# A change to a kernel

A Trainium2 kernel in raw Bass. Each change is traced through the code before it is run; then its result is given, and at the end why.

## The inputs

From the reference program:

~~~python
kernel_name = 'mk_audio_tower_d1_tok_audfeat512_r4_3cecf3'
~~~

The reference program's inputs, by name, type and shape:

~~~text
x: float32 [64, 750, 32]
L0_tok_W: float32 [128, 512]
L0_tok_b: float32 [128]
L0_attn_Wq: float32 [128, 128]
L0_attn_bq: float32 [128]
L0_attn_Wk: float32 [128, 128]
L0_attn_bk: float32 [128]
L0_attn_Wv: float32 [128, 128]
L0_attn_bv: float32 [128]
L0_attn_Wo: float32 [128, 128]
L0_attn_bo: float32 [128]
L0_ffn_W_q: float32 [128, 1024]
L0_ffn_keys: float32 [8, 64, 2, 64]
L0_ffn_down_embed: float32 [16384, 128]
L0_ffn_up_embed: float32 [16384, 128]
~~~

## The kernel

This version passes the check below. Parts that the changes do not touch are left out, as marked.

~~~python
from contextlib import ExitStack
import concourse.bass as bass
from concourse import mybir
F32 = mybir.dt.float32
ALU = mybir.AluOpType
ACT = mybir.ActivationFunctionType
AX_X = mybir.AxisListType.X
BATCH, SEQ, FEAT = 64, 750, 32
PATCH, STRIDE = 16, 8
DM = 128
NP = (SEQ - PATCH) // STRIDE + 1
NSEG = NP + 1
NCH = PATCH * FEAT // 128
HEADS, DK = 8, 16
KEYS, DKEY, TOPK = 64, 64, 16
EPS = 1e-5
GB = 4
NG = BATCH // GB
COLS = GB * NP
TILES = 3
T0 = [0, 128, COLS - 128]
SKIP = [0, 0, 2 * 128 - (COLS - 128)]
def staircase(k):
    row = [k // (i + 1) for i in range(k)]
# ... lines 25 to 34 left out
PAIRS = [i * TOPK + j for i in range(TOPK) for j in range(TOPK // (i + 1))]
NSIM = 2 * HEADS * KEYS
SIMW = NSIM + NC
SCH = 3
CW = SIMW // SCH
TAKEN = -2.0 ** 126
C_TOK, C_ATT, C_ID, C_CEN, C_DOWN = 0, 512, 1024, 1152, 1280
C_COL = C_DOWN + NC
C_END = C_COL + 7
COL_B, COL_BQ, COL_BK, COL_BV, COL_BO, COL_ME, COL_MO = range(7)
def wait(eng, sem, value):
    if not (isinstance(value, int) and value <= 0):
        eng.wait_ge(sem, value)
def build(nc, x, wpack, qkpack, up, out):
    out_rows = out.rearrange("b p d -> (b p) d")
    with ExitStack() as ctx:
        def sb(name, shape):
            return ctx.enter_context(nc.sbuf_tensor(name, shape, F32))
        def bank(name):
            return ctx.enter_context(nc.psum_tensor(name, [128, 512], F32))
        def sem(name):
            return ctx.enter_context(nc.semaphore(name))
        w_tok = sb("w_tok", [128, NCH, DM])
        w_att = sb("w_att", [128, 4, DM])
        ident = sb("ident", [128, 128])
# ... lines 60 to 90 left out
        h2T = [sb(f"h2T{i}", [128, COLS]) for i in range(2)]
# ... lines 92 to 94 left out
        rstd2 = sb("rstd2", [128, TILES])
        xn2 = sb("xn2", [128, TILES, DM])
        xn2T = sb("xn2T", [128, TILES, 128])
        h2R = sb("h2R", [128, COLS])
        sims = sb("sims", [128, TILES, SIMW])
        best = sb("best", [128, TILES, 2, HEADS, TOPK])
        cand = sb("cand", [128, TILES, HEADS, NC])
# ... lines 102 to 120 left out
        out_sb = sb("out_sb", [128, TILES, DM])
        W0, W1, S0, S1, PT, CT, F0, F1 = [bank(f"ps{i}") for i in range(8)]
        S = [S0, S1]
        FB = [F0, F1]
# ... lines 125 to 141 left out
        q_ready, k_ready, v_ready = sem("q_ready"), sem("k_ready"), sem("v_ready")
# ... lines 143 to 155 left out
        h2_ps, h2T_ready = sem("h2_ps"), sem("h2T_ready")
        hc2_ps, hc2_ready = sem("hc2_ps"), sem("hc2_ready")
        ln2 = sem("ln2")
        xn2_ready = sem("xn2_ready")
        xn2T_ps, xn2T_ready = sem("xn2T_ps"), sem("xn2T_ready")
        sim_ps, sim_ready = sem("sim_ps"), sem("sim_ready")
        best_done = sem("best_done")
        cand_ready = sem("cand_ready")
        top_done = sem("top_done")
        gel_ready = sem("gel_ready")
        h2R_ready = sem("h2R_ready")
        shifted_ready = sem("shifted_ready")
        weights_exp = sem("weights_exp")
        den_ready, rden_ready = sem("den_ready"), sem("rden_ready")
# ... lines 170 to 172 left out
        out_ps, out_ready = sem("out_ps"), sem("out_ready")
        stored = [sem(f"stored{t}") for t in range(TILES)]
        N_FIRST, N_FFN = 16 * 5, 16 * 3
        FIRST, LAST = 6, NG - 2
        def steps(step):
            for g in range(-1, FIRST):
                step(g, g)
            with step.engine.Fori(FIRST, LAST - 1, 2) as g:
                step(g, FIRST)
                step(g + 1, FIRST + 1)
            for g in range(LAST, NG + 4):
                step(g, g)
        def has(group):
            return 0 <= group < NG
        def late_parts(group):
            return [(t, range(t, t + 1)) for t in range(TILES)] if group == NG - 1 else [(0, range(TILES))]
        def own_wait(eng, passed):
            eng.sem_inc(passed, 1)
        block = ctx.enter_context(nc.Block())
        @block.sync
        def _(sp):
            sp.dma_start(w_tok[:], wpack[:, C_TOK:C_ATT].rearrange("p (c d) -> p c d", c=NCH)).then_inc(first_loaded, 16)
            sp.dma_start(xT[:], x[0]).then_inc(x_loaded, 16)
            sp.dma_start(cols[:], wpack[:, C_COL:C_END]).then_inc(first_loaded, 16)
            sp.dma_start(center[:], wpack[:, C_CEN:C_DOWN]).then_inc(first_loaded, 16)
            sp.dma_start(ident[:], wpack[:, C_ID:C_CEN]).then_inc(first_loaded, 16)
            sp.dma_start(w_att[:], wpack[:, C_ATT:C_ID].rearrange("p (c d) -> p c d", c=4)).then_inc(first_loaded, 16)
            sp.dma_start(w_sim[:, NSIM:SIMW], wpack[:, C_DOWN:C_COL]).then_inc(ffn_loaded, 16)
            sp.dma_start(qk[:], qkpack).then_inc(ffn_loaded, 16)
            sp.wait_ge(filled, 1)
            sp.dma_start(w_up[0:NC, :], up).then_inc(ffn_loaded, 16)
            def step(g, G):
                if has(G + 2):
                    sp.wait_ge(tok_ps, g + 2)
                    sp.dma_start(xT[:], x[g + 2]).then_inc(x_loaded, 16)
                if has(G - 3):
                    for n, tiles in late_parts(G - 3):
                        sp.wait_ge(out_ready, g - 3 + n + 1)
                        for t in tiles:
                            row = COLS * (g - 3) + T0[t] + SKIP[t]
                            sp.dma_start(out_rows[bass.ds(row, 128 - SKIP[t]), :],
                                         out_sb[SKIP[t]:128, t, :]).then_inc(stored[t], 16)
            step.engine = sp
            steps(step)
            for t in range(TILES):
                sp.wait_ge(stored[t], 16 * NG)
        @block.tensor
        def _(pe):
            mm, tr = nc.tensor.matmul, nc.tensor.transpose
            def front_tok(g):
                pe.wait_ge(x_loaded, 16 * (g + 1))
                wait(pe, v_ready, g)
                wait(pe, out_ready, g - 4)
                for c in range(NCH):
                    last = mm(W0[:, 0:COLS], w_tok[:, c, :], xT[:, :, c % 2, c // 2:c // 2 + NP],
                              start=(c == 0), stop=(c == NCH - 1))
                last.then_inc(tok_ps, 1)
            def front_center(g, G):
                pe.wait_ge(hT_ready, g + 1)
                for b in range(GB):
                    last = mm(W0[0:NP, b * DM:(b + 1) * DM], hT[G % 2][:, b * NP:(b + 1) * NP], center[:],
                              start=True, stop=True)
                last.then_inc(hc_ps, 1)
            def front_xnT(g):
                pe.wait_ge(xn_ready, g + 1)
                for b in range(GB):
                    last = tr(W0[:, b * NP:(b + 1) * NP], xn[:, b, :], ident[0:NP, 0:NP])
                last.then_inc(xnT_ps, 1)
            def front_q(g):
                pe.wait_ge(xnT_ready, g + 1)
                mm(W0[:, 0:COLS], w_att[:, 0, :], xnT[:], start=True, stop=True).then_inc(q_ps, 1)
            def front_k(g):
                wait(pe, hc2_ready, g - 1)
                mm(W1[:, 0:COLS], w_att[:, 1, :], xnT[:], start=True, stop=True).then_inc(k_ps, 1)
            def front_v(g):
                pe.wait_ge(q_ready, g + 1)
                for b in range(GB):
                    last = mm(W0[0:NP, b * DM:(b + 1) * DM], xnT[:, b * NP:(b + 1) * NP],
                              w_att[:, 2, :], start=True, stop=True)
                last.then_inc(v_ps, 1)
            def scores(g, G, n):
                pair, strip = n // 4, n % 4
                if n == 0:
                    pe.wait_ge(q_ready, g + 1)
                    pe.wait_ge(k_ready, g + 1)
                wait(pe, exp_ready, 8 * g + n - 1)
                r = 32 * strip
                for j in range(4):
                    b, q = 2 * pair + j // 2, (q_even, q_odd)[j % 2][G % 2]
                    last = mm(S[n % 2][0:NP, j * NP:(j + 1) * NP], q[r:r + 32, b * NP:(b + 1) * NP],
                              kT[G % 2][r:r + 32, b * NP:(b + 1) * NP], start=True, stop=True)
                last.then_inc(s_ps, 1)
# ... lines 265 to 270 left out
            def values(g, G, n):
                pair, strip = n // 4, n % 4
                pe.wait_ge(pT_ready, 8 * g + n + 1)
                if n == 0:
                    pe.wait_ge(v_ready, g + 1)
                if n % 4 == 0:
                    wait(pe, cu_ready, 2 * g + n // 4)
# ... lines 278 to 280 left out
                    last = mm(CT[32 * (h % 4):32 * (h % 4) + 32, at:at + NP],
                              vx[G % 2][:, 2 * pair + b, h, :], probsT[n % 2][:, j, :], start=True, stop=True)
                last.then_inc(pv_ps, 1)
            def ctx_back(g, pair):
                pe.wait_ge(cu_ready, 2 * g + pair + 1)
                if pair == 0:
                    wait(pe, xn2T_ready, g)
                else:
                    pe.wait_ge(ctx_copied, 2 * g + 1)
                for i in range(4):
                    last = tr(W1[0:NP, i * 128:(i + 1) * 128], cu[:, pair, i * NP:(i + 1) * NP], ident[:])
                last.then_inc(cuT_ps, 1)
            def tail_ctxT(g):
                pe.wait_ge(ctx_ready, 2 * g + 2)
                for b in range(GB):
                    last = tr(W1[:, b * NP:(b + 1) * NP], ctx_tok[:, b, :], ident[0:NP, 0:NP])
                last.then_inc(ctxT_ps, 1)
            def tail_h2(g):
                pe.wait_ge(ctxT_ready, g + 1)
                pe.wait_ge(hR_ready, g + 1)
                mm(W1[:, 0:COLS], w_att[:, 3, :], ctxT[:], start=True, stop=False)
                mm(W1[:, 0:COLS], ident[:], hR[:], start=False, stop=True).then_inc(h2_ps, 1)
            def tail_center(g, G):
                pe.wait_ge(h2T_ready, g + 1)
                for t in range(TILES):
                    last = mm(W1[:, t * 128:(t + 1) * 128], h2T[G % 2][:, T0[t]:T0[t] + 128], center[:],
                              start=True, stop=True)
                last.then_inc(hc2_ps, 1)
            def tail_xn2T(g, G):
                pe.wait_ge(xn2_ready, g + 1)
                if has(G + 2):
                    pe.wait_ge(k_ready, g + 3)
                for t in range(TILES):
                    last = tr(W1[:, t * 128:(t + 1) * 128], xn2[:, t, :], ident[:])
                last.then_inc(xn2T_ps, 1)
            def sim(f, fG, t, k):
                c = SCH * t + k
                if c == 0:
                    pe.wait_ge(xn2T_ready, f + 1)
                    if fG == 0:
                        pe.wait_ge(wsim_ready, 3)
                wait(pe, sim_ready, 9 * f + c - 1)
                mm(FB[(fG + c) % 2][:, 0:CW], xn2T[:, t, :], w_sim[:, k * CW:(k + 1) * CW],
                   start=True, stop=True).then_inc(sim_ps, 1)
            def late_uT(e, G, n, tiles):
                pe.wait_ge(u_ready, e + n + 1)
                if has(G + 4):
                    pe.wait_ge(v_ready, e + 5)
                wait(pe, out_ready, e + n)
                for t in tiles:
                    last = tr(W0[:, t * 128:(t + 1) * 128], u[:, t, :], ident[:])
                last.then_inc(uT_ps, 1)
            def late_out(e, n, tiles):
                pe.wait_ge(uT_ready, e + n + 1)
                pe.wait_ge(h2R_ready, e + 1)
                for t in tiles:
                    at = W0[:, t * DM:(t + 1) * DM]
                    mm(at, uT[:, t, :], w_up[:], start=True, stop=False)
                    last = mm(at, h2R[:, T0[t]:T0[t] + 128], ident[:], start=False, stop=True)
                last.then_inc(out_ps, 1)
            def fold_keys():
                pe.wait_ge(ffn_loaded, N_FFN)
                for i in range(2 * HEADS):
                    last = mm(FB[i // HEADS][:, (i % HEADS) * KEYS:(i % HEADS + 1) * KEYS],
                              qk[:, i * DM:(i + 1) * DM],
                              qk[:, 2 * HEADS * DM + i * KEYS:2 * HEADS * DM + (i + 1) * KEYS],
                              start=True, stop=True)
                    if i % HEADS == HEADS - 1:
                        last.then_inc(wsim_ps, 1)
            pe.wait_ge(first_loaded, N_FIRST)
            mm(CT[:, 0:1], w_att[:, 3, :], cols[:, COL_BV:COL_BV + 1], start=True, stop=True).then_inc(bo_ps, 1)
            pe.wait_ge(filled, 5)
            def step(g, G):
                slot = [[] for _ in range(8)]
                if has(G + 1):
                    slot[0].append(lambda: front_tok(g + 1))
                if has(G - 2):
                    for i, (t, k) in zip((0, 0, 1, 2, 3, 4), [(t, k) for t in (1, 2) for k in range(SCH)]):
                        slot[i].append(lambda t=t, k=k: sim(g - 2, G - 2, t, k))
                if has(G - 1):
                    slot[0].append(lambda: ctx_back(g - 1, 1))
                    slot[1].append(lambda: tail_ctxT(g - 1))
                    slot[2].append(lambda: tail_h2(g - 1))
                    slot[3].append(lambda: tail_center(g - 1, G - 1))
                if has(G + 1):
                    slot[1].append(lambda: front_center(g + 1, G + 1))
                    slot[3].append(lambda: front_xnT(g + 1))
                    slot[4].append(lambda: front_q(g + 1))
                    slot[4].append(lambda: front_k(g + 1))
                    slot[5].append(lambda: front_v(g + 1))
                if has(G):
                    slot[6].append(lambda: ctx_back(g, 0))
                if has(G - 1):
                    slot[5].append(lambda: tail_xn2T(g - 1, G - 1))
                    for i, k in zip((6, 6, 7), range(SCH)):
                        slot[i].append(lambda k=k: sim(g - 1, G - 1, 0, k))
                if has(G - 3):
                    for n, tiles in late_parts(G - 3):
                        slot[6 + min(n, 1)].append(lambda n=n, tiles=tiles: late_uT(g - 3, G - 3, n, tiles))
                        slot[7].append(lambda n=n, tiles=tiles: late_out(g - 3, n, tiles))
                for n in range(8):
                    if n < 6 and has(G):
                        scores(g, G, n + 2)
                    if n >= 6 and has(G + 1):
                        scores(g + 1, G + 1, n - 6)
                    if has(G):
                        probs_T(g, n)
                    if n >= 1 and has(G):
                        values(g, G, n - 1)
                    if n == 0 and has(G - 1):
                        values(g - 1, G - 1, 7)
                    for part in slot[n]:
                        part()
                    if n == 2 and G == -1:
                        fold_keys()
# ... lines 396 to 398 left out
        def _(act):
            run = nc.scalar.activation
            def bias(i):
                return cols[:, i:i + 1]
            def front_hT(g, G):
                act.wait_ge(tok_ps, g + 1)
                wait(act, hR_ready, g - 1)
                run(hT[G % 2][:], W0[:, 0:COLS], ACT.Identity, bias=bias(COL_B)).then_inc(hT_ready, 1)
            def front_hc(g):
                act.wait_ge(hc_ps, g + 1)
# ... lines 409 to 412 left out
                last.then_inc(hc_ready, 1)
            def save_h(g, G):
                act.wait_ge(hT_ready, g + 1)
                wait(act, h2_ps, g)
                run(hR[:], hT[G % 2][:], ACT.Copy).then_inc(hR_ready, 1)
            def save_h2(e, G):
                act.wait_ge(h2T_ready, e + 1)
                wait(act, out_ps, e)
                run(h2R[:], h2T[G % 2][:], ACT.Copy).then_inc(h2R_ready, 1)
            def front_xnT(g):
                act.wait_ge(xnT_ps, g + 1)
                run(xnT[:], W0[:, 0:COLS], ACT.Copy).then_inc(xnT_ready, 1)
            def front_q(g, G):
                act.wait_ge(q_ps, g + 1)
                run(q_even[G % 2][:], W0[:, 0:COLS], ACT.Identity, bias=bq_even[:], scale=bias(COL_ME))
                run(q_odd[G % 2][:], W0[:, 0:COLS], ACT.Identity, bias=bq_odd[:], scale=bias(COL_MO)).then_inc(q_ready, 1)
            def front_k(g, G):
                act.wait_ge(k_ps, g + 1)
                run(kT[G % 2][:], W1[:, 0:COLS], ACT.Identity, bias=bias(COL_BK)).then_inc(k_ready, 1)
            def front_v(g, G):
                act.wait_ge(v_ps, g + 1)
                run(vx[G % 2][:, :, :, 0:DK], W0[0:NP, :].rearrange("p (b h d) -> p b h d", b=GB, h=HEADS),
                    ACT.Copy).then_inc(v_ready, 1)
            def exps(g, n):
                act.wait_ge(max_ready, 8 * g + n + 1)
                wait(act, pT_ps, 8 * g + n - 1)
                for j in range(4):
                    last = run(probs[n % 2][:, j, :], S[n % 2][0:NP, j * NP:(j + 1) * NP], ACT.Exp,
                               bias=negm[:, n, j:j + 1])
                last.then_inc(exp_ready, 1)
            def copy_pT(g, n):
                act.wait_ge(pT_ps, 8 * g + n + 1)
                wait(act, pv_ps, 8 * g + n - 1)
                run(probsT[n % 2][:], PT[0:NP, 0:COLS].rearrange("p (j q) -> p j q", j=4),
                    ACT.Copy).then_inc(pT_ready, 1)
            def copy_cu(g, pair):
                act.wait_ge(pv_ps, 8 * g + 4 * pair + 4)
                run(cu[:, pair, :], CT[:, 0:COLS], ACT.Copy).then_inc(cu_ready, 1)
            def copy_ctx(g, pair):
                act.wait_ge(cuT_ps, 2 * g + pair + 1)
                wait(act, ctx_ready, 2 * g + pair)
                run(ctx_raw[:], W1[0:NP, :].rearrange("p (i c) -> p i c", c=32), ACT.Copy).then_inc(ctx_copied, 1)
            def tail_ctxT(g):
                act.wait_ge(ctxT_ps, g + 1)
                run(ctxT[:], W1[:, 0:COLS], ACT.Copy).then_inc(ctxT_ready, 1)
            def tail_h2(g, G):
                act.wait_ge(h2_ps, g + 1)
                wait(act, h2R_ready, g - 1)
                run(h2T[G % 2][:], W1[:, 0:COLS], ACT.Identity, bias=bo_all[:]).then_inc(h2T_ready, 1)
            def tail_hc(g):
                act.wait_ge(hc2_ps, g + 1)
                run(hc2[:], W1[:, 0:TILES * DM].rearrange("p (t d) -> p t d", t=TILES), ACT.Copy)
                for t in range(TILES):
                    last = run(junk[:, 1, t, :], W1[:, t * DM:(t + 1) * DM], ACT.Square, accum_out=ss2[:, t:t + 1])
                last.then_inc(hc2_ready, 1)
            def tail_xn2T(g):
                act.wait_ge(xn2T_ps, g + 1)
                run(xn2T[:], W1[:, 0:TILES * 128].rearrange("p (t d) -> p t d", t=TILES),
                    ACT.Copy).then_inc(xn2T_ready, 1)
            def copy_sim(f, fG, t, k):
                c = SCH * t + k
                act.wait_ge(sim_ps, 9 * f + c + 1)
                if k == 0:
                    wait(act, best_done, 18 * (f - 1) + 6 * t + 6)
                if c == 2:
                    wait(act, gel_ready, f)
                run(sims[:, t, k * CW:(k + 1) * CW], FB[(fG + c) % 2][:, 0:CW], ACT.Copy).then_inc(sim_ready, 1)
            def gelu(f):
                act.wait_ge(sim_ready, 9 * f + 9)
                wait(act, u_ready, f)
                run(gel[:], sims[:, :, NSIM:SIMW], ACT.Gelu).then_inc(gel_ready, 1)
            def late_exp(e, t):
                act.wait_ge(shifted_ready, TILES * e + t + 1)
                wait(act, u_ready, e)
# ... lines 487 to 489 left out
            def late_uT(e, n, tiles):
                act.wait_ge(uT_ps, e + n + 1)
                run(uT[:, tiles[0]:tiles[-1] + 1, :],
                    W0[:, tiles[0] * 128:(tiles[-1] + 1) * 128].rearrange("p (t d) -> p t d", d=128),
                    ACT.Copy).then_inc(uT_ready, 1)
            def late_out(e, n, tiles):
                act.wait_ge(out_ps, e + n + 1)
                for t in tiles:
                    wait(act, stored[t], 16 * e)
                run(out_sb[:, tiles[0]:tiles[-1] + 1, :],
                    W0[:, tiles[0] * DM:(tiles[-1] + 1) * DM].rearrange("p (t d) -> p t d", d=DM),
                    ACT.Copy).then_inc(out_ready, 1)
            def copy_wsim():
                for i in range(2):
                    act.wait_ge(wsim_ps, i + 1)
                    run(w_sim[:, i * 512:(i + 1) * 512], FB[i][:], ACT.Copy).then_inc(wsim_ready, 1)
            act.wait_ge(bo_ps, 1)
            run(bo_all[:], CT[:, 0:1], ACT.Identity, bias=bias(COL_BO)).then_inc(wsim_ready, 1)
            act.wait_ge(filled, 5)
            def step(g, G):
                slot = [[] for _ in range(8)]
                def put(i, part, *args):
                    slot[i].append(lambda: part(*args))
                if has(G - 4) and G - 4 < NG - 1:
                    put(0, late_out, g - 4, 0, range(TILES))
                if has(G - 2):
                    put(0, copy_sim, g - 2, G - 2, 0, 2)
                if has(G - 3):
                    put(0, save_h2, g - 3, G - 3)
                    if G - 3 < NG - 1:
                        put(0, late_exp, g - 3, 0)
                if has(G - 1):
                    put(0, copy_cu, g - 1, 1)
                if has(G + 1):
                    put(1, front_hT, g + 1, G + 1)
                if has(G - 1):
                    put(1, copy_ctx, g - 1, 1)
                if has(G - 2):
                    put(1, copy_sim, g - 2, G - 2, 1, 0)
                    put(1, copy_sim, g - 2, G - 2, 1, 1)
                if has(G - 3) and G - 3 < NG - 1:
                    put(1, late_exp, g - 3, 1)
                if has(G - 1):
                    put(2, tail_ctxT, g - 1)
                if has(G + 1):
                    put(2, front_hc, g + 1)
                if has(G - 2):
                    put(2, copy_sim, g - 2, G - 2, 1, 2)
                if has(G - 1):
                    put(3, tail_h2, g - 1, G - 1)
                if has(G - 2):
                    put(3, copy_sim, g - 2, G - 2, 2, 0)
                if has(G - 3):
                    put(3, late_exp, g - 3, 2)
                if has(G):
                    put(3, save_h, g, G)
                if has(G + 1):
                    put(4, front_xnT, g + 1)
                if has(G - 1):
                    put(4, tail_hc, g - 1)
                if has(G - 2):
                    put(4, copy_sim, g - 2, G - 2, 2, 1)
                if has(G + 1):
                    put(5, front_q, g + 1, G + 1)
                    put(5, front_k, g + 1, G + 1)
                if has(G):
                    put(5, copy_cu, g, 0)
                if has(G - 2):
                    put(5, copy_sim, g - 2, G - 2, 2, 2)
                if has(G + 1):
                    put(6, front_v, g + 1, G + 1)
                if has(G - 1):
                    put(6, tail_xn2T, g - 1)
                if has(G - 3):
                    for n, tiles in late_parts(G - 3):
                        put(7, late_uT, g - 3, n, tiles)
                        if G - 3 == NG - 1:
                            put(7, late_out, g - 3, n, tiles)
                if has(G):
                    put(7, copy_ctx, g, 0)
                if has(G - 1):
                    put(7, copy_sim, g - 1, G - 1, 0, 0)
                    put(7, copy_sim, g - 1, G - 1, 0, 1)
                if has(G - 2):
                    put(7, gelu, g - 2)
                if G - 2 == NG - 1:
                    for t in range(TILES - 1):
                        put(7, late_exp, g - 2, t)
                for n in range(8):
                    if has(G):
                        exps(g, n)
# ... lines 581 to 591 left out
        def _(dve):
            def first_topk(f, t, i):
                p, rnd = i % 2, i // 2
                base = 18 * f + 6 * t
# ... lines 596 to 642 left out
            def invert_den(e, n, tiles):
                dve.wait_ge(den_ready, e + n + 1)
                wait(dve, u_ready, e + n)
                at = slice(tiles[0], tiles[-1] + 1)
                dve.reciprocal(rden[:, at, :], den[:, at, :]).then_inc(rden_ready, 1)
            dve.memset(w_up[:], 0.0).then_inc(filled, 1)
            for v in vx:
# ... lines 650 to 659 left out
            dve.tensor_tensor(bq_odd[:], cols[:, COL_BQ:COL_BQ + 1], cols[:, COL_MO:COL_MO + 1],
                              ALU.mult).then_inc(filled, 1)
            def step(g, G):
                f, e = g - 2, g - 3
                work = []
                for what, has_it, group, t, k in (
                        (second_topk, has(G - 3), e, 2, 8), (first_topk, has(G - 2), f, 0, 6),
                        (first_topk, has(G - 2), f, 1, 6), (second_topk, has(G - 2), f, 0, 8),
                        (first_topk, has(G - 2), f, 2, 6), (second_topk, has(G - 2), f, 1, 8)):
                    for i in range(k):
                        work.append([lambda what=what, group=group, t=t, i=i: what(group, t, i)] if has_it else [])
                def put(i, part, *args):
                    work[i].append(lambda: part(*args))
                for i, n in zip((3, 9, 12, 16, 19, 26), range(2, 8)):
                    if has(G):
                        put(i, row_max, g, n)
                for i, n in zip((30, 35), range(2)):
                    if has(G + 1):
                        put(i, row_max, g + 1, n)
                if has(G - 3):
                    for n, tiles in late_parts(G - 3)[-2:]:
                        put((0, 3, -1)[n] if G - 3 == NG - 1 else 18, invert_den, e, n, tiles)
                if G - 2 == NG - 1:
                    put(31, invert_den, f, *late_parts(G - 2)[0])
                if has(G - 1):
                    put(7, invert_sums, g - 1, 1)
                if has(G):
                    put(34, invert_sums, g, 0)
                for parts in work:
                    for part in parts:
                        part()
# ... lines 691 to 693 left out
        def _(pool):
            tt, ts = nc.gpsimd.tensor_tensor, nc.gpsimd.tensor_scalar
            def layernorm(ready, chain, done, g, squares, v, r, src, dst, n):
# ... lines 697 to 702 left out
                tt(dst[:], src[:], r[:].unsqueeze(2).to_broadcast([v.shape[0], n, DM]), ALU.mult).then_inc(done, 1)
            def front_ln(g):
                layernorm(hc_ready, ln1, xn_ready, g, ss, var, rstd, hc, xn, GB)
            def tail_ln(g):
                layernorm(hc2_ready, ln2, xn2_ready, g, ss2, var2, rstd2, hc2, xn2, TILES)
            def sums(f, t):
                pool.wait_ge(best_done, 18 * f + 6 * t + 6)
                wait(pool, top_done, 24 * (f - 1) + 8 * t + 8)
                wait(pool, shifted_ready, TILES * (f - 1) + t + 1)
                for sums_of, starts, runs in ((cand8, ROW0_8, RUNS8), (cand, ROW0, RUNS)):
                    for i, n, w in runs:
                        dst = sums_of[:, t, :, starts[i]:starts[i] + n * w].rearrange("p h (n w) -> p h n w", n=n)
                        sx = best[:, t, 0, :, i:i + n].unsqueeze(3).to_broadcast([128, HEADS, n, w])
                        sy = best[:, t, 1, :, 0:w].unsqueeze(2).to_broadcast([128, HEADS, n, w])
                        last = tt(dst, sx, sy, ALU.add)
                last.then_inc(cand_ready, 1)
            def shift(e, t):
                pool.wait_ge(top_done, 24 * e + 8 * t + 8)
                wait(pool, weights_exp, TILES * e)
                tt(shifted[:, t, 0:HEADS * NC].rearrange("p (h c) -> p h c", h=HEADS), cand[:, t, :, :],
                   top[:, t, :, 0:1].to_broadcast([128, HEADS, NC]), ALU.subtract)
                tt(shifted[:, t, HEADS * NC:].rearrange("p (h c) -> p h c", h=HEADS), top[:, t, :, :],
                   top[:, t, :, 0:1].to_broadcast([128, HEADS, TOPK]), ALU.subtract).then_inc(shifted_ready, 1)
            def normalise(g, pair):
                pool.wait_ge(rl_ready, 2 * g + pair + 1)
                if pair == 0:
                    wait(pool, ctxT_ps, g)
                dst = ctx_tok[:, 2 * pair:2 * pair + 2, :].rearrange("p b (h d) -> p (b h) d", d=DK)
                tt(dst, ctx_raw[:, :, 0:DK], rl[:].unsqueeze(2).to_broadcast([NP, 16, DK]),
                   ALU.mult).then_inc(ctx_ready, 1)
            def denominators(e, n, tiles):
                at, base = slice(tiles[0], tiles[-1] + 1), 3 * (e + n)
                pool.wait_ge(weights_exp, TILES * e + tiles[-1] + 1)
                src = expd[:, at, HEADS * NC:].rearrange("p t (h k) -> p t h k", h=HEADS)
                tt(den8[:, at], src[:, :, :, 0:8], src[:, :, :, 8:16], ALU.add).then_inc(den_chain, 1)
                pool.wait_ge(den_chain, base + 1)
                tt(den4[:, at], den8[:, at, :, 0:4], den8[:, at, :, 4:8], ALU.add).then_inc(den_chain, 1)
                pool.wait_ge(den_chain, base + 2)
                tt(den2[:, at], den4[:, at, :, 0:2], den4[:, at, :, 2:4], ALU.add).then_inc(den_chain, 1)
                pool.wait_ge(den_chain, base + 3)
                tt(den[:, at, :], den2[:, at, :, 0], den2[:, at, :, 1], ALU.add).then_inc(den_ready, 1)
            def weights(e, n, tiles):
                at, base, width = slice(tiles[0], tiles[-1] + 1), 5 * (e + n), [128, len(tiles), HEADS, NC]
                tt(wsel[:, at], expd[:, at, 0:HEADS * NC].rearrange("p t (h c) -> p t h c", h=HEADS),
                   taken[:, at], ALU.mult).then_inc(wchain, 1)
                pool.wait_ge(wchain, base + 1)
                pool.wait_ge(rden_ready, e + n + 1)
                tt(wnorm[:, at], wsel[:, at], rden[:, at, :].unsqueeze(3).to_broadcast(width),
                   ALU.mult).then_inc(wchain, 1)
            def weigh(e, n, tiles):
                at, base = slice(tiles[0], tiles[-1] + 1), 5 * (e + n)
                pool.wait_ge(wchain, base + 2)
                tt(wsum4[:, at], wnorm[:, at, 0:4], wnorm[:, at, 4:8], ALU.add).then_inc(wchain, 1)
                pool.wait_ge(wchain, base + 3)
                tt(wsum2[:, at], wsum4[:, at, 0:2], wsum4[:, at, 2:4], ALU.add).then_inc(wchain, 1)
                pool.wait_ge(wchain, base + 4)
                tt(wsum1[:, at], wsum2[:, at, 0], wsum2[:, at, 1], ALU.add).then_inc(wchain, 1)
                pool.wait_ge(wchain, base + 5)
                pool.wait_ge(gel_ready, e + 1)
                wait(pool, uT_ps, e + n)
                tt(u[:, at, 0:NC], wsum1[:, at], gel[:, at], ALU.mult).then_inc(u_ready, 1)
            def last_part(e, t):
                part = late_parts(NG - 1)[t]
                shift(e, t)
                denominators(e, *part)
                weights(e, *part)
                weigh(e, *part)
            pool.wait_ge(filled, 5)
            def step(g, G):
                f, e = g - 2, g - 3
                if G - 3 == NG - 1:
                    last_part(e, 2)
                    return
                late = (0, range(TILES))
                if has(G - 3):
                    shift(e, 0)
                    shift(e, 1)
                if has(G - 1):
                    normalise(g - 1, 1)
                if has(G - 3):
                    shift(e, 2)
                if has(G + 1):
                    front_ln(g + 1)
                if has(G - 2):
                    sums(f, 0)
                if has(G - 3):
                    denominators(e, *late)
                    weights(e, *late)
                if has(G - 1):
                    tail_ln(g - 1)
                if has(G - 2):
                    sums(f, 1)
                if has(G - 3):
                    weigh(e, *late)
                if has(G):
                    normalise(g, 0)
                if G - 2 == NG - 1:
                    last_part(f, 0)
                if has(G - 2):
                    sums(f, 2)
                if G - 2 == NG - 1:
                    last_part(f, 1)
            step.engine = pool
            steps(step)
def kernel(x, L0_tok_W, L0_tok_b, L0_attn_Wq, L0_attn_bq, L0_attn_Wk, L0_attn_bk, L0_attn_Wv, L0_attn_bv,
# ... lines 808 to 814 left out
    row = np.arange(128)
    even = (row // DK % 2 == 0).astype(np.float32) * DK ** -0.5
    odd = (row // DK % 2 == 1).astype(np.float32) * DK ** -0.5
    ident = np.eye(128, dtype=np.float32)
# ... lines 819 to 830 left out
    args = [nc.dram_tensor(name, a.shape, F32, kind="ExternalInput").ap() for name, a in arrays.items()]
    out = nc.dram_tensor("out_0_dram", (BATCH, NP, DM), F32, kind="ExternalOutput").ap()
# ... lines 833 to 836 left out
~~~

## The check

Each version is built for the chip and then run in the instruction-level simulator with its race detector on. The run must end, and the outputs must be finite and agree with the reference within bounds. A version can fail by a data race, a semaphore race, a deadlock, NaN or inf, wrong values, a read of memory that it has not written, or a refusal by the build. The simulator fills memory that was never written with NaN and refuses most reads of bytes that still belong to an earlier tile.

## Change 1, to the kernel above

~~~diff
--- before.py
+++ after.py
@@ -95,7 +95,6 @@
         rstd2 = sb("rstd2", [128, TILES])
         xn2 = sb("xn2", [128, TILES, DM])
         xn2T = sb("xn2T", [128, TILES, 128])
-        h2R = sb("h2R", [128, COLS])
         sims = sb("sims", [128, TILES, SIMW])
         best = sb("best", [128, TILES, 2, HEADS, TOPK])
         cand = sb("cand", [128, TILES, HEADS, NC])
@@ -163,7 +162,6 @@
         cand_ready = sem("cand_ready")
         top_done = sem("top_done")
         gel_ready = sem("gel_ready")
-        h2R_ready = sem("h2R_ready")
         shifted_ready = sem("shifted_ready")
         weights_exp = sem("weights_exp")
         den_ready, rden_ready = sem("den_ready"), sem("rden_ready")
@@ -180,7 +178,7 @@
             with step.engine.Fori(FIRST, LAST - 1, 2) as g:
                 step(g, FIRST)
                 step(g + 1, FIRST + 1)
-            for g in range(LAST, NG + 4):
+            for g in range(LAST, NG + 2):
                 step(g, g)
         def has(group):
             return 0 <= group < NG
@@ -201,17 +199,21 @@
             sp.dma_start(qk[:], qkpack).then_inc(ffn_loaded, 16)
             sp.wait_ge(filled, 1)
             sp.dma_start(w_up[0:NC, :], up).then_inc(ffn_loaded, 16)
+            def store(e, n, tiles):
+                sp.wait_ge(out_ready, e + n + 1)
+                for t in tiles:
+                    row = COLS * e + T0[t] + SKIP[t]
+                    sp.dma_start(out_rows[bass.ds(row, 128 - SKIP[t]), :],
+                                 out_sb[SKIP[t]:128, t, :]).then_inc(stored[t], 16)
             def step(g, G):
                 if has(G + 2):
                     sp.wait_ge(tok_ps, g + 2)
                     sp.dma_start(xT[:], x[g + 2]).then_inc(x_loaded, 16)
                 if has(G - 3):
-                    for n, tiles in late_parts(G - 3):
-                        sp.wait_ge(out_ready, g - 3 + n + 1)
-                        for t in tiles:
-                            row = COLS * (g - 3) + T0[t] + SKIP[t]
-                            sp.dma_start(out_rows[bass.ds(row, 128 - SKIP[t]), :],
-                                         out_sb[SKIP[t]:128, t, :]).then_inc(stored[t], 16)
+                    store(g - 3, 0, range(TILES))
+                if G - 2 == NG - 1:
+                    for n, tiles in late_parts(G - 2):
+                        store(g - 2, n, tiles)
             step.engine = sp
             steps(step)
             for t in range(TILES):
@@ -222,7 +224,7 @@
             def front_tok(g):
                 pe.wait_ge(x_loaded, 16 * (g + 1))
                 wait(pe, v_ready, g)
-                wait(pe, out_ready, g - 4)
+                wait(pe, out_ready, g - 3)
                 for c in range(NCH):
                     last = mm(W0[:, 0:COLS], w_tok[:, c, :], xT[:, :, c % 2, c // 2:c // 2 + NP],
                               start=(c == 0), stop=(c == NCH - 1))
@@ -242,7 +244,7 @@
                 pe.wait_ge(xnT_ready, g + 1)
                 mm(W0[:, 0:COLS], w_att[:, 0, :], xnT[:], start=True, stop=True).then_inc(q_ps, 1)
             def front_k(g):
-                wait(pe, hc2_ready, g - 1)
+                wait(pe, xn2T_ready, g - 1)
                 mm(W1[:, 0:COLS], w_att[:, 1, :], xnT[:], start=True, stop=True).then_inc(k_ps, 1)
             def front_v(g):
                 pe.wait_ge(q_ready, g + 1)
@@ -281,10 +283,12 @@
                     last = mm(CT[32 * (h % 4):32 * (h % 4) + 32, at:at + NP],
                               vx[G % 2][:, 2 * pair + b, h, :], probsT[n % 2][:, j, :], start=True, stop=True)
                 last.then_inc(pv_ps, 1)
-            def ctx_back(g, pair):
+            def ctx_back(g, G, pair):
                 pe.wait_ge(cu_ready, 2 * g + pair + 1)
                 if pair == 0:
                     wait(pe, xn2T_ready, g)
+                    if has(G + 1):
+                        pe.wait_ge(k_ready, g + 2)
                 else:
                     pe.wait_ge(ctx_copied, 2 * g + 1)
                 for i in range(4):
@@ -306,10 +310,8 @@
                     last = mm(W1[:, t * 128:(t + 1) * 128], h2T[G % 2][:, T0[t]:T0[t] + 128], center[:],
                               start=True, stop=True)
                 last.then_inc(hc2_ps, 1)
-            def tail_xn2T(g, G):
+            def tail_xn2T(g):
                 pe.wait_ge(xn2_ready, g + 1)
-                if has(G + 2):
-                    pe.wait_ge(k_ready, g + 3)
                 for t in range(TILES):
                     last = tr(W1[:, t * 128:(t + 1) * 128], xn2[:, t, :], ident[:])
                 last.then_inc(xn2T_ps, 1)
@@ -324,19 +326,18 @@
                    start=True, stop=True).then_inc(sim_ps, 1)
             def late_uT(e, G, n, tiles):
                 pe.wait_ge(u_ready, e + n + 1)
-                if has(G + 4):
-                    pe.wait_ge(v_ready, e + 5)
+                if has(G + 3):
+                    pe.wait_ge(v_ready, e + 4)
                 wait(pe, out_ready, e + n)
                 for t in tiles:
                     last = tr(W0[:, t * 128:(t + 1) * 128], u[:, t, :], ident[:])
                 last.then_inc(uT_ps, 1)
-            def late_out(e, n, tiles):
+            def late_out(e, G, n, tiles):
                 pe.wait_ge(uT_ready, e + n + 1)
-                pe.wait_ge(h2R_ready, e + 1)
                 for t in tiles:
                     at = W0[:, t * DM:(t + 1) * DM]
                     mm(at, uT[:, t, :], w_up[:], start=True, stop=False)
-                    last = mm(at, h2R[:, T0[t]:T0[t] + 128], ident[:], start=False, stop=True)
+                    last = mm(at, h2T[G % 2][:, T0[t]:T0[t] + 128], ident[:], start=False, stop=True)
                 last.then_inc(out_ps, 1)
             def fold_keys():
                 pe.wait_ge(ffn_loaded, N_FFN)
@@ -352,32 +353,33 @@
             pe.wait_ge(filled, 5)
             def step(g, G):
                 slot = [[] for _ in range(8)]
+                def put(i, part, *args):
+                    slot[i].append(lambda: part(*args))
+                if has(G - 3):
+                    put(0, late_out, g - 3, G - 3, 0, range(TILES))
+                if has(G - 1):
+                    put(0, ctx_back, g - 1, G - 1, 1)
+                    put(1, tail_ctxT, g - 1)
+                    put(1, tail_h2, g - 1)
+                    put(2, tail_center, g - 1, G - 1)
+                    put(3, tail_xn2T, g - 1)
+                    sim_slots = 3, 3, 4, 5, 5, 6, 6, 7, 7
+                    for i, (t, k) in zip(sim_slots, [(t, k) for t in range(TILES) for k in range(SCH)]):
+                        put(i, sim, g - 1, G - 1, t, k)
                 if has(G + 1):
-                    slot[0].append(lambda: front_tok(g + 1))
+                    put(0, front_tok, g + 1)
+                    put(1, front_center, g + 1, G + 1)
+                    put(3, front_xnT, g + 1)
+                    put(4, front_q, g + 1)
+                    put(4, front_k, g + 1)
+                    put(5, front_v, g + 1)
+                if has(G):
+                    put(6, ctx_back, g, G, 0)
                 if has(G - 2):
-                    for i, (t, k) in zip((0, 0, 1, 2, 3, 4), [(t, k) for t in (1, 2) for k in range(SCH)]):
-                        slot[i].append(lambda t=t, k=k: sim(g - 2, G - 2, t, k))
-                if has(G - 1):
-                    slot[0].append(lambda: ctx_back(g - 1, 1))
-                    slot[1].append(lambda: tail_ctxT(g - 1))
-                    slot[2].append(lambda: tail_h2(g - 1))
-                    slot[3].append(lambda: tail_center(g - 1, G - 1))
-                if has(G + 1):
-                    slot[1].append(lambda: front_center(g + 1, G + 1))
-                    slot[3].append(lambda: front_xnT(g + 1))
-                    slot[4].append(lambda: front_q(g + 1))
-                    slot[4].append(lambda: front_k(g + 1))
-                    slot[5].append(lambda: front_v(g + 1))
-                if has(G):
-                    slot[6].append(lambda: ctx_back(g, 0))
-                if has(G - 1):
-                    slot[5].append(lambda: tail_xn2T(g - 1, G - 1))
-                    for i, k in zip((6, 6, 7), range(SCH)):
-                        slot[i].append(lambda k=k: sim(g - 1, G - 1, 0, k))
-                if has(G - 3):
-                    for n, tiles in late_parts(G - 3):
-                        slot[6 + min(n, 1)].append(lambda n=n, tiles=tiles: late_uT(g - 3, G - 3, n, tiles))
-                        slot[7].append(lambda n=n, tiles=tiles: late_out(g - 3, n, tiles))
+                    for n, tiles in late_parts(G - 2):
+                        put(7, late_uT, g - 2, G - 2, n, tiles)
+                        if G - 2 == NG - 1:
+                            put(7, late_out, g - 2, G - 2, n, tiles)
                 for n in range(8):
                     if n < 6 and has(G):
                         scores(g, G, n + 2)
@@ -415,10 +417,6 @@
                 act.wait_ge(hT_ready, g + 1)
                 wait(act, h2_ps, g)
                 run(hR[:], hT[G % 2][:], ACT.Copy).then_inc(hR_ready, 1)
-            def save_h2(e, G):
-                act.wait_ge(h2T_ready, e + 1)
-                wait(act, out_ps, e)
-                run(h2R[:], h2T[G % 2][:], ACT.Copy).then_inc(h2R_ready, 1)
             def front_xnT(g):
                 act.wait_ge(xnT_ps, g + 1)
                 run(xnT[:], W0[:, 0:COLS], ACT.Copy).then_inc(xnT_ready, 1)
@@ -457,7 +455,7 @@
                 run(ctxT[:], W1[:, 0:COLS], ACT.Copy).then_inc(ctxT_ready, 1)
             def tail_h2(g, G):
                 act.wait_ge(h2_ps, g + 1)
-                wait(act, h2R_ready, g - 1)
+                wait(act, out_ps, g - 1)
                 run(h2T[G % 2][:], W1[:, 0:COLS], ACT.Identity, bias=bo_all[:]).then_inc(h2T_ready, 1)
             def tail_hc(g):
                 act.wait_ge(hc2_ps, g + 1)
@@ -467,6 +465,7 @@
                 last.then_inc(hc2_ready, 1)
             def tail_xn2T(g):
                 act.wait_ge(xn2T_ps, g + 1)
+                wait(act, sim_ps, 9 * g)
                 run(xn2T[:], W1[:, 0:TILES * 128].rearrange("p (t d) -> p t d", t=TILES),
                     ACT.Copy).then_inc(xn2T_ready, 1)
             def copy_sim(f, fG, t, k):
@@ -510,71 +509,43 @@
                 slot = [[] for _ in range(8)]
                 def put(i, part, *args):
                     slot[i].append(lambda: part(*args))
-                if has(G - 4) and G - 4 < NG - 1:
-                    put(0, late_out, g - 4, 0, range(TILES))
-                if has(G - 2):
-                    put(0, copy_sim, g - 2, G - 2, 0, 2)
                 if has(G - 3):
-                    put(0, save_h2, g - 3, G - 3)
-                    if G - 3 < NG - 1:
-                        put(0, late_exp, g - 3, 0)
+                    put(0, late_out, g - 3, 0, range(TILES))
                 if has(G - 1):
                     put(0, copy_cu, g - 1, 1)
+                    put(0, copy_ctx, g - 1, 1)
+                    put(1, tail_ctxT, g - 1)
+                    put(1, tail_h2, g - 1, G - 1)
+                    put(2, tail_hc, g - 1)
+                    put(3, tail_xn2T, g - 1)
+                    sim_slots = 3, 3, 4, 5, 5, 6, 6, 7, 7
+                    for i, (t, k) in zip(sim_slots, [(t, k) for t in range(TILES) for k in range(SCH)]):
+                        put(i, copy_sim, g - 1, G - 1, t, k)
+                if has(G - 2):
+                    put(0, gelu, g - 2)
+                    if G - 2 < NG - 1:
+                        put(1, late_exp, g - 2, 0)
+                    put(3, late_exp, g - 2, 1)
+                    put(4, late_exp, g - 2, 2)
+                if has(G):
+                    put(2, save_h, g, G)
                 if has(G + 1):
                     put(1, front_hT, g + 1, G + 1)
-                if has(G - 1):
-                    put(1, copy_ctx, g - 1, 1)
-                if has(G - 2):
-                    put(1, copy_sim, g - 2, G - 2, 1, 0)
-                    put(1, copy_sim, g - 2, G - 2, 1, 1)
-                if has(G - 3) and G - 3 < NG - 1:
-                    put(1, late_exp, g - 3, 1)
-                if has(G - 1):
-                    put(2, tail_ctxT, g - 1)
-                if has(G + 1):
                     put(2, front_hc, g + 1)
-                if has(G - 2):
-                    put(2, copy_sim, g - 2, G - 2, 1, 2)
-                if has(G - 1):
-                    put(3, tail_h2, g - 1, G - 1)
-                if has(G - 2):
-                    put(3, copy_sim, g - 2, G - 2, 2, 0)
-                if has(G - 3):
-                    put(3, late_exp, g - 3, 2)
-                if has(G):
-                    put(3, save_h, g, G)
-                if has(G + 1):
                     put(4, front_xnT, g + 1)
-                if has(G - 1):
-                    put(4, tail_hc, g - 1)
-                if has(G - 2):
-                    put(4, copy_sim, g - 2, G - 2, 2, 1)
-                if has(G + 1):
                     put(5, front_q, g + 1, G + 1)
                     put(5, front_k, g + 1, G + 1)
+                    put(6, front_v, g + 1, G + 1)
                 if has(G):
                     put(5, copy_cu, g, 0)
+                    put(7, copy_ctx, g, 0)
+                if G - 1 == NG - 1:
+                    put(7, late_exp, g - 1, 0)
                 if has(G - 2):
-                    put(5, copy_sim, g - 2, G - 2, 2, 2)
-                if has(G + 1):
-                    put(6, front_v, g + 1, G + 1)
-                if has(G - 1):
-                    put(6, tail_xn2T, g - 1)
-                if has(G - 3):
-                    for n, tiles in late_parts(G - 3):
-                        put(7, late_uT, g - 3, n, tiles)
-                        if G - 3 == NG - 1:
-                            put(7, late_out, g - 3, n, tiles)
-                if has(G):
-                    put(7, copy_ctx, g, 0)
-                if has(G - 1):
-                    put(7, copy_sim, g - 1, G - 1, 0, 0)
-                    put(7, copy_sim, g - 1, G - 1, 0, 1)
-                if has(G - 2):
-                    put(7, gelu, g - 2)
-                if G - 2 == NG - 1:
-                    for t in range(TILES - 1):
-                        put(7, late_exp, g - 2, t)
+                    for n, tiles in late_parts(G - 2):
+                        put(7, late_uT, g - 2, n, tiles)
+                        if G - 2 == NG - 1:
+                            put(7, late_out, g - 2, n, tiles)
                 for n in range(8):
                     if has(G):
                         exps(g, n)
@@ -660,31 +631,31 @@
             dve.tensor_tensor(bq_odd[:], cols[:, COL_BQ:COL_BQ + 1], cols[:, COL_MO:COL_MO + 1],
                               ALU.mult).then_inc(filled, 1)
             def step(g, G):
-                f, e = g - 2, g - 3
+                f, e = g - 1, g - 2
                 work = []
                 for what, has_it, group, t, k in (
-                        (second_topk, has(G - 3), e, 2, 8), (first_topk, has(G - 2), f, 0, 6),
-                        (first_topk, has(G - 2), f, 1, 6), (second_topk, has(G - 2), f, 0, 8),
-                        (first_topk, has(G - 2), f, 2, 6), (second_topk, has(G - 2), f, 1, 8)):
+                        (first_topk, has(G - 2), e, 2, 6), (second_topk, has(G - 2), e, 1, 8),
+                        (second_topk, has(G - 2), e, 2, 8), (first_topk, has(G - 1), f, 0, 6),
+                        (first_topk, has(G - 1), f, 1, 6), (second_topk, has(G - 1), f, 0, 8)):
                     for i in range(k):
                         work.append([lambda what=what, group=group, t=t, i=i: what(group, t, i)] if has_it else [])
                 def put(i, part, *args):
                     work[i].append(lambda: part(*args))
-                for i, n in zip((3, 9, 12, 16, 19, 26), range(2, 8)):
-                    if has(G):
+                if has(G):
+                    for i, n in zip((1, 4, 9, 18, 24, 27), range(2, 8)):
                         put(i, row_max, g, n)
-                for i, n in zip((30, 35), range(2)):
-                    if has(G + 1):
+                if has(G + 1):
+                    for i, n in zip((29, 34), range(2)):
                         put(i, row_max, g + 1, n)
-                if has(G - 3):
-                    for n, tiles in late_parts(G - 3)[-2:]:
-                        put((0, 3, -1)[n] if G - 3 == NG - 1 else 18, invert_den, e, n, tiles)
+                if has(G - 1):
+                    put(4, invert_sums, g - 1, 1)
+                if has(G):
+                    put(36, invert_sums, g, 0)
                 if G - 2 == NG - 1:
-                    put(31, invert_den, f, *late_parts(G - 2)[0])
-                if has(G - 1):
-                    put(7, invert_sums, g - 1, 1)
-                if has(G):
-                    put(34, invert_sums, g, 0)
+                    for i, (n, tiles) in zip((5, 18, 41), late_parts(G - 2)):
+                        put(i, invert_den, e, n, tiles)
+                elif has(G - 2):
+                    put(25, invert_den, e, 0, range(TILES))
                 for parts in work:
                     for part in parts:
                         part()
@@ -769,39 +740,27 @@
                 weigh(e, *part)
             pool.wait_ge(filled, 5)
             def step(g, G):
-                f, e = g - 2, g - 3
-                if G - 3 == NG - 1:
-                    last_part(e, 2)
-                    return
-                late = (0, range(TILES))
-                if has(G - 3):
-                    shift(e, 0)
-                    shift(e, 1)
-                if has(G - 1):
-                    normalise(g - 1, 1)
-                if has(G - 3):
-                    shift(e, 2)
-                if has(G + 1):
-                    front_ln(g + 1)
-                if has(G - 2):
-                    sums(f, 0)
-                if has(G - 3):
-                    denominators(e, *late)
-                    weights(e, *late)
-                if has(G - 1):
-                    tail_ln(g - 1)
-                if has(G - 2):
-                    sums(f, 1)
-                if has(G - 3):
-                    weigh(e, *late)
-                if has(G):
-                    normalise(g, 0)
-                if G - 2 == NG - 1:
-                    last_part(f, 0)
-                if has(G - 2):
-                    sums(f, 2)
-                if G - 2 == NG - 1:
-                    last_part(f, 1)
+                f, e = g - 1, g - 2
+                late, end = (0, range(TILES)), G - 2 == NG - 1
+                for present, part, *args in (
+                        (has(G - 2) and not end, shift, e, 0),
+                        (end, last_part, e, 0),
+                        (has(G - 1), normalise, g - 1, 1),
+                        (has(G - 2), sums, e, 2),
+                        (has(G + 1), front_ln, g + 1),
+                        (has(G - 1), tail_ln, g - 1),
+                        (has(G - 2) and not end, shift, e, 1),
+                        (has(G - 2) and not end, shift, e, 2),
+                        (has(G - 2) and not end, denominators, e, *late),
+                        (has(G - 2) and not end, weights, e, *late),
+                        (end, last_part, e, 1),
+                        (end, last_part, e, 2),
+                        (has(G - 1), sums, f, 0),
+                        (has(G - 2) and not end, weigh, e, *late),
+                        (has(G), normalise, g, 0),
+                        (has(G - 1), sums, f, 1)):
+                    if present:
+                        part(*args)
             step.engine = pool
             steps(step)
 def kernel(x, L0_tok_W, L0_tok_b, L0_attn_Wq, L0_attn_bq, L0_attn_Wk, L0_attn_bk, L0_attn_Wv, L0_attn_bv,
~~~

### Trace

**1. The diff, hunk by hunk.**
- Buffer `h2R` and semaphore `h2R_ready` go.
- `steps` ends at `NG + 2` instead of `NG + 4`.
- SP: stores move into `store`. The last group is stored at G = 17.
- PE, waits: `front_tok` on `out_ready, g - 3`; `front_k` on `xn2T_ready, g - 1`; `ctx_back` gains `k_ready, g + 2`; `tail_xn2T` loses its `k_ready` wait; `late_uT` on `v_ready, e + 4`.
- PE, data: `late_out` reads `h2T[G % 2]` directly.
- PE, `step`: new slots. All nine sims of group g-1 run in slots 3, 3, 4, 5, 5, 6, 6, 7, 7.
- ACT: `save_h2` goes; `tail_h2` waits `out_ps, g - 1`; `tail_xn2T` waits `sim_ps, 9 * g`; new slots, with the nine `copy_sim` in the same slot numbers.
- DVE: new work list, with f = g-1 and e = g-2.
- Pool: new part order.

**2. Trip counts.** LAST = 14, so the final Python trips are 14 to 17. `store(g - 3, ...)` reaches group 14 at G = 17, and `G - 2 == NG - 1` adds group 15 there. The loop covers g = 6 to 13 with G = 6 or 7, so parities match. SP's final wait for `16 * NG` on each `stored[t]` gets 16 stores.

**3. Is `h2T` overwritten before the moved read?** `late_out(g-3)` reads `h2T[(G-3) % 2]` in PE slot 0. ACT's `tail_h2(g-1)` writes the same half and has `wait(act, out_ps, g - 1)`; for group g-1 that is g-2, the count left by `late_out(g-3)`. The PE already waited `h2T_ready` for this data in `tail_center`. The removed `h2R_ready` waits leave no gap here.

**4. Bank W0.** At step g, slot 7, `late_uT(g-2)` waits `v_ready` at g+2, so ACT's `front_v(g+1)` has read the bank. `late_out` waits `uT_ready`. In the next step `front_tok(g+2)` waits `out_ready` at g-1, which is `late_out(g-2)` copied out. Near the end, e = 13 has no `v_ready` wait, but e = 12 had already waited 16 for the last group. No two engines meet in W0.

**5. Bank W1.** The order per step is ctx_back(g-1,1), tail_ctxT, tail_h2, tail_center, tail_xn2T, front_k(g+1), ctx_back(g,0). `front_k(g+1)` waits `xn2T_ready` at g, given by `tail_xn2T(g-1)`. `ctx_back(g,0)` waits `k_ready` at g+2. `tail_xn2T` follows `xn2_ready`, which follows `hc2_ready`, so ACT has finished with the `hc2` bank contents. The dropped `k_ready` wait is replaced by the one in `ctx_back(g,0)`, since `tail_xn2T` now runs ahead of `front_k`.

**6. `xn2T`, `sims` and the FB banks.** `wait(act, sim_ps, 9 * g)` holds the `xn2T` overwrite until all earlier sims are done. `FB[(fG + c) % 2]` alternates across groups because nine is odd, and `sim` waits `sim_ready, 9 * f + c - 1`. `gelu(g-2)` in slot 0 precedes the copy with c = 2, which waits `gel_ready, f`. These places are ordered.

**7. Does the new ACT order still feed the PE?** The PE issues each trip n as scores, `probs_T`, `values(g, n - 1)`, then `slot[n]`. Take G = g = 1, the first step with both has(G) and has(G-1).

PE, n = 5: before `slot[5]` it runs `values(1, 1, 4)`. There `n % 4 == 0`, so `wait(pe, cu_ready, 2 * g + n // 4)` asks for 2 + 1 = 3.

Increments of `cu_ready` come only from `copy_cu`: (0,0) gives 1, (0,1) gives 2, and (1,0) gives 3. The third is `put(5, copy_cu, g, 0)` in ACT slot 5 of this step.

ACT slot 5 is filled in put order. The has(G-1) block comes first: `sim_slots = 3, 3, 4, 5, 5, 6, 6, 7, 7` puts `copy_sim(0, 0, 1, 0)` and `copy_sim(0, 0, 1, 1)` there. Then follow `front_q`, `front_k`, and last `copy_cu(1, 0)`.

`copy_sim(0, 0, 1, 0)` has c = 3 and executes `act.wait_ge(sim_ps, 9 * f + c + 1)`, that is 4.

**8. Who raises `sim_ps` to 4?** Only `sim` on the PE. Slots 3, 3 and 4 issue c = 0, 1, 2, so `sim_ps` stands at 3 when n = 5 begins. c = 3 is `put(5, sim, ...)`, which the PE runs in `slot[5]`, after `values(1, 1, 4)`.

So the PE waits for `cu_ready` 3 before it can issue sim c = 3, and ACT waits for sim c = 3 before it can issue `copy_cu(1, 0)`. Could either overtake? The Trainium skill's PSUM page says ScalarE's queue is strict FIFO; on the TensorE only LDWEIGHTS is pulled ahead, and MATMULs stay in program order. A wait of the PE stream stands in front of the sim. The cycle does not open.

**9. Could the left-out ACT loop change this?** Its lines 581 to 591 are not visible. The order inside slot 5 is set by visible `put` calls, and running parts backwards would break other visible orders, such as `late_uT` before `late_out` in slot 7. In the old code slot 5 held `front_q`, `front_k`, `copy_cu(g, 0)` and only then `copy_sim(2, 2)`, whose sim was in PE slot 4, already past. So the old order had neither half of the cycle.

**10. Is it met earlier?** At G = 0 there is no has(G-1), hence no sims: ACT slot 5 is `front_q(1)`, `front_k(1)`, `copy_cu(0,0)`, and the PE issued both projections in slot 4. Step 0 goes through. At G = 1 slots 0 to 4, ACT's `copy_sim` c = 0, 1, 2 match sims whose preceding `values(1, 0..3)` need `cu_ready` 2 at most, given by `copy_cu(0,1)` in ACT slot 0. The stall is thus first met at G = 1, n = 5.

**11. Remaining places, briefly.** DVE idx 22, `first_topk(f, 0)`, would depend on the ACT slot 4 copy, and idx 25, `invert_den`, on `late_exp(e, 2)` in ACT slot 4, which needs the shifts after idx 21; this runs forward. At G = 17, `last_part(15, 1)` waits `uT_ps` 16, given by `late_uT(15, 0)`, which needs only `u_ready` 16 and `out_ready` 15; no second cycle is visible. The waits inside `second_topk`, `first_topk` and `layernorm` are left out.

**12. Weighing.** Buffer and bank hand-overs hold on the printed lines. The cycle between PE `values(1, 1, 4)` and ACT `copy_sim(0, 0, 1, 0)` is independent of timing and depends only on printed waits and in-order streams. The forecast is a hang in step 1, before any output is stored.

Verdict before the run: it deadlocks (chance of passing: 4 in 100).

### Result

The version deadlocked.

~~~text
DeadlockException: Deadlock detected!
simulate(): machine quiescent with 46 timeline(s) still parked — deadlock:
  core 0 I-2730: parked on SemWait { wait: SyncWait { sync_type: semaphore, id: 145, ant_name: Some("sim_ps"), wait_mode: sem_ge_imm, wait_value: Some(4), wait_reg: None }, receive_overhead_ns: 8 }
  core 0 I-4391: parked on SemWait { wait: SyncWait { sync_type: semaphore, id: 146, ant_name: Some("sim_ready"), wait_mode: sem_ge_imm, wait_value: Some(6), wait_reg: None }, receive_overhead_ns: 11 }
  core 0 I-541: parked on SemWait { wait: SyncWait { sync_type: semaphore, id: 130, ant_name: Some("cu_ready"), wait_mode: sem_ge_imm, wait_value: Some(3), wait_reg: None }, receive_overhead_ns: 29 }
[cut]
~~~

## Trying a fix

Steps 7 and 8 found this: `sim_ps` 4 is ACT's `copy_sim` with c = 3, and `cu_ready` 3 is the PE's `values(1, 1, 4)`. `sim_ready` 6 likely belongs to DVE's left-out `first_topk`, a follower. `copy_cu(g, 0)` must lead slot 5.

~~~diff
--- before.py
+++ after.py
@@ -512,4 +512,6 @@
                 if has(G - 3):
                     put(0, late_out, g - 3, 0, range(TILES))
+                if has(G):
+                    put(5, copy_cu, g, 0)
                 if has(G - 1):
                     put(0, copy_cu, g - 1, 1)
@@ -538,5 +540,4 @@
                     put(6, front_v, g + 1, G + 1)
                 if has(G):
-                    put(5, copy_cu, g, 0)
                     put(7, copy_ctx, g, 0)
                 if G - 1 == NG - 1:
~~~

`copy_cu(g, 0)` waits only for `pv_ps` 8g + 4, raised by `values(g, G, 3)` in PE trip 4, so it no longer depends on sim c = 3. The PE then passes `values(g, G, 4)` and issues slot 5. No count changes and no buffer grows. The other printed waits run forward through G = 17. The risk is a race or cycle in left-out DVE or layernorm lines that the early hang hid. Chance of passing: 84 in 100.

The patched version passed the check.

The run confirms that moving `copy_cu(g, 0)` ahead of the slot 5 sim copies lets the simulator finish; it was not run on a chip. That it must lead slot 5 was too strict: a place after `front_q` and `front_k` but ahead of the sim copies would open this cycle too (not run). The patch cures the fault and keeps the whole change. It gives up a little freedom on ACT: the slot 5 sim copies, `front_q` and `front_k` now queue behind `copy_cu(g, 0)` and its wait on `pv_ps`. Naming `first_topk` as the waiter on `sim_ready` was a guess at left-out lines. No other printed place needs mending.

## Why change 1 failed

The rule is the code's own waits plus in-order issue, which the Trainium skill's PSUM page gives as strict FIFO for ScalarE and program order for MATMULs. Before the change, ACT slot 5 released the PE through `copy_cu` ahead of its one sim copy, and that copy's sim stood in an earlier PE slot. A chip would hang as well (not run).

The trace in hindsight. The forecast was right. Steps 7, 8 and 10 decided it, and they hold. Step 9 relied on the left-out ACT slot loop running parts in `put` order; the message and the passing run agree with that order. Steps 5 and 11 lean on partly left-out `layernorm` and top-k waits. The patched version keeps the bank, `h2T` and `xn2T` hand-overs of steps 3 to 6 and the end order of step 11, so in the simulator those doubts are settled; on a chip they are not run.

To carry over. When work is moved between per-step slots on two in-order engines, list each engine's waits and increments in issue order, within a slot and across slots, including parts that run before the slot list. A copy placed ahead of an increment that its producer's engine waits for first closes a cycle.
